# Two transformer layers with latent attention over a context and routed feed-forward

A Trainium2 kernel in raw Bass, and a series of changes to it. Each change is traced through the code, then its result is given.

The kernel merges weights in a setup phase. Each layer then runs G = 4 passes of `nc.Fori(0, G)` over groups of eight sequences. Inside a pass the tensor, scalar, vector and GpSimd engines all walk the same list `steps` from `schedule(layer)`, while the sync engine loads context and weights. The class `Regions` gives each PSUM region a "filled" and a "drained" semaphore, so that a matmul result is read before its region is used again. Other buffers are ordered by named semaphores such as x_high, x_low, dve_sum and pool_sum, and many float32 operands are split into a high and a low part for the matmuls.

## The inputs

The reference program's inputs, by name, type and shape:

~~~text
x: float32 [32, 56, 256]
ctx_512: float32 [32, 1500, 64]
L0_xattn_Wq: float32 [2048, 256]
L0_xattn_w_kc_q: float32 [16, 128, 192]
L0_xattn_w_kc_kv: float32 [16, 128, 64]
L0_xattn_W_qr: float32 [16, 192, 64]
L0_xattn_W_kr: float32 [16, 64, 64]
L0_xattn_Wo: float32 [256, 2048]
L0_ffn_gate_weight: float32 [16, 256]
L0_ffn_expert_bias: float32 [16]
L0_ffn_gate_proj: float32 [16, 128, 256]
L0_ffn_up_proj: float32 [16, 128, 256]
L0_ffn_down_proj: float32 [16, 256, 128]
L0_ffn_shared_gate: float32 [128, 256]
L0_ffn_shared_up: float32 [128, 256]
L0_ffn_shared_down: float32 [256, 128]
L1_xattn_Wq: float32 [2048, 256]
L1_xattn_w_kc_q: float32 [16, 128, 192]
L1_xattn_w_kc_kv: float32 [16, 128, 64]
L1_xattn_W_qr: float32 [16, 192, 64]
L1_xattn_W_kr: float32 [16, 64, 64]
L1_xattn_Wo: float32 [256, 2048]
L1_ffn_gate_w: float32 [8, 256]
L1_ffn_w_up: float32 [704, 256]
L1_ffn_w_gate: float32 [704, 256]
L1_ffn_w_down: float32 [256, 704]
L1_ffn_up_A: float32 [8, 16, 256]
L1_ffn_up_B: float32 [8, 704, 16]
L1_ffn_gate_A: float32 [8, 16, 256]
L1_ffn_gate_B: float32 [8, 704, 16]
L1_ffn_down_A: float32 [8, 16, 704]
L1_ffn_down_B: float32 [8, 256, 16]
~~~

## The kernel

This version passes the check below. Parts that the changes do not touch are left out, as marked.

~~~python
from contextlib import ExitStack
import concourse.bass as bass
import numpy as np
from concourse import mybir
ALU = mybir.AluOpType
ACT = mybir.ActivationFunctionType
AX = mybir.AxisListType
F32 = mybir.dt.float32
F32R = mybir.dt.float32r
B, S, L, D = 32, 56, 1500, 256
H, HK, DC, DCQ, DR = 16, 128, 64, 192, 64
BG = 8
G = B // BG
NT = BG * S
NQ = H * S
HQ = NQ // 2
LT, LP = 12, 125
LB = L // 3
KT = D // 128
HALF = DCQ // 2
NMAX = NQ // 128
NPROB = 4
POOL_TILES = 10
E0, TOP0, GRP0 = 16, 4, 4
E1, RANK = 8, 16
I0 = 128
HID = 704
MT = -(-HID // 128)
RT = NT // 112
TR = NT // RT
NEG = -3.0e38
EPS = 1e-5
WSLOT = 4
HSLOTS = (4, 6)
SPLIT_AHEAD = 2
def head_rows(t):
    return (128 * t + 127) // S
def schedule(layer):
    steps = []
    spin = [0]
    def add(kind, *key, region=None):
        steps.append((kind, key, region))
    def turn():
        spin[0] += 1
        return 3 + (spin[0] - 1) % 3
    def keys(j):
        for c in range(3):
            add("keyT", j, c, region=turn())
    def maxima(j, tiles):
        for t in tiles:
            for c in range(3):
                add("smax", j, t, c, region=turn())
# ... lines 53 to 79 left out
    add("maxneg", 0)
    add("maxT", 0, region=turn())
    last = None
    for c in range(3):
        add("kone", 0, c)
    for j in range(BG):
        for t in range(LT):
            if t == 1 and j:
                add("kone", j, 2)
            if t in (5, 9) and j + 1 < BG:
                add("kone", j + 1, t // 4 - 1)
            add("score", j, t, region=t % 2)
            if last is not None:
                add("mix", *last)
                if last[1] == LT - 1:
                    add("context", last[0])
            last = (j, t)
            if j + 1 < BG:
                if t == 0:
                    keys(j + 1)
                if 2 <= t < NMAX + 2:
                    maxima(j + 1, [t - 2])
                if t == NMAX + 2:
                    add("maxneg", j + 1)
                if t == NMAX + 3:
                    add("maxT", j + 1, region=turn())
            if t == 1 and j:
                add("norm", j - 1, region=turn())
            if t == NMAX + 3 and j + 2 < BG:
                add("rotate", j + 2)
                add("rope", j + 2)
    add("mix", *last)
    add("context", BG - 1)
    add("norm", BG - 1, region=turn())
    add("attn", region=0)
    add("mean", 1, region=2)
    add("var", 1, region=5)
    add("xsplit", 1)
    add("route", region=1)
    if layer == 0:
        for i in range(2):
            add("esplit", i)
        add("gateup", 0, region=0)
        add("cwT", region=3)
        for i in range(E0 + 1):
# ... lines 125 to 145 left out
class Regions:
    def __init__(self, steps, filled, drained):
        self.full, self.empty, self.at, self.before = filled, drained, {}, {}
        used = [0] * len(filled)
        for kind, key, region in steps:
            if region is not None:
                self.before[kind, key] = (region, used[region])
                used[region] += 1
                self.at[kind, key] = (region, used[region])
        self.used = used
    def room(self, eng, kind, *key):
        r, n = self.before[kind, key]
        if n:
            eng.wait_ge(self.empty[r], n)
    def filled(self, kind, *key):
        r, n = self.at[kind, key]
        return self.full[r], n
    def drained(self, kind, *key):
        r, n = self.at[kind, key]
        return self.empty[r], n
    def signal_filled(self, kind, *key):
        return self.full[self.at[kind, key][0]], 1
    def signal_drained(self, kind, *key):
        return self.empty[self.at[kind, key][0]], 1
def rope_tables():
    def table(n, dim):
        inv = (1.0 / 10000.0 ** (np.arange(0, dim, 2, dtype=np.float32) / np.float32(dim))).astype(np.float32)
        f = np.arange(n, dtype=np.float32)[:, None] * inv[None, :]
        return np.repeat(np.sin(f), 2, axis=-1), np.repeat(np.cos(f), 2, axis=-1)
# ... lines 175 to 177 left out
    lay = lambda a: np.tile(a.T, (1, BG))
# ... lines 179 to 182 left out
def before_masks(n):
    return np.tril(np.ones((n, n), np.float32), -1).reshape(1, n * n)
def build_program(nc, a, scratch, out, x_mid):
    top = ExitStack()
    with top:
        def sb(name, shape, dt=F32, stack=top):
            return stack.enter_context(nc.sbuf_tensor(name, shape, dt))
        wide = [top.enter_context(nc.psum_tensor(f"wide{i}", [128, 2, 512], F32)) for i in range(2)]
        single = [top.enter_context(nc.psum_tensor(f"single{i}", [128, 512], F32)) for i in range(4)]
# ... lines 192 to 205 left out
        setup_sems = {n: top.enter_context(nc.semaphore(n)) for n in s_names}
# ... lines 207 to 214 left out
        sems = {n: top.enter_context(nc.semaphore(n)) for n in group_names}
# ... lines 216 to 223 left out
            def _(sp):
                for dst, name in ((cosk, "cosk"), (sink, "sink")):
                    sp.dma_start(dst[:].rearrange("p a b -> p (a b)"), a[name]).then_inc(load, 16)
                sp.dma_start(ident[:], a["ident"]).then_inc(load, 16)
                for dst, name in ((tie4, "tie4"), (tie8, "tie8"), (tie16, "tie16"), (bias0, "bias")):
                    src = a[name]
                    sp.dma_start(dst[:], src.broadcast_to([TR, src.shape[1]])).then_inc(load, 16)
                sp.wait_ge(load, 7 * 16)
            @block.vector
            def _(dve):
                nc.vector.memset(ones[:], 1.0)
                nc.vector.memset(mean_w[:], 1.0 / D)
                nc.vector.memset(eps[:], EPS)
                nc.vector.memset(pick[:].bitcast(F32), 0.0).then_inc(setup_sems["setup_const"], 1)
                dve.wait_ge(setup_sems["setup_const"], 1)
                dve.wait_ge(load, 7 * 16)
                for r in (0, 32):
                    nc.vector.tensor_copy(pick[r:r + E0, :], ident[r:r + E0, r:r + E0])
# ... lines 242 to 252 left out
    def raw_weights(n, stack):
        buf = lambda name, shape: sb(f"{name}_raw{n}", shape, stack=stack)
        r = dict(wq=buf("wq", [128, H, D]), kcq=buf("kcq", [128, H, DCQ]), kckv=buf("kckv", [128, H, DC]),
                 wo=buf("wo", [128, H, D]), wqr=buf("wqr", [DR, H, DCQ]), wkr=buf("wkr", [DR, H, DC]))
        loads = [(r["wqr"][:], a[f"wqr{n}"]), (r["wkr"][:], a[f"wkr{n}"]),
                 (r["wq"][:], a[f"wq{n}"].rearrange("(h k) f -> k h f", k=HK)),
                 (r["kcq"][:], a[f"kcq{n}"].rearrange("h k q -> k h q")),
                 (r["kckv"][:], a[f"kckv{n}"].rearrange("h k d -> k h d")),
                 (r["wo"][:], a[f"wo{n}"].rearrange("(h k) f -> k h f", k=HK))]
        return r, loads
# ... lines 263 to 270 left out
        def place(item):
            kind, h, c = item
            if kind == "wvo":
                p = 64 * (h // (H // 2))
                return m["wvo"][p:p + DC, h % (H // 2), :], (p, p + DC), D
            rows, width = {"w2": (HALF, 2 * DC), "w1": (128, DCQ), "w1t": (HALF, D), "wabs": (128, 2 * DC)}[kind]
            return m[kind][:, c, h, :], (0, rows), width
        with nc.Block() as block:
            @block.sync
            def _(sp):
                for dst, src in loads + later:
                    sp.dma_start(dst, src).then_inc(load, 16)
                for k in range(2):
                    sp.wait_ge(copied[k], (len(items) + 1 - k) // 2)
                for dst, src in stores:
                    sp.dma_start(dst, src).then_inc(load, 16)
                sp.wait_ge(load, 16 * (len(loads) + len(later) + len(stores)))
# ... lines 288 to 312 left out
            def copies(eng, k, copy):
                for i, item in enumerate(items):
                    if i % 2 == k:
                        dst, (p, q), width = place(item)
                        eng.wait_ge(full, i + 1)
                        copy(dst, banks[i % 8][p:q, 0:width]).then_inc(copied[k], 1)
            @block.scalar
            def _(act):
                copies(act, 0, lambda dst, src: nc.scalar.activation(dst, src, ACT.Copy))
            @block.vector
            def _(dve):
                copies(dve, 1, nc.vector.tensor_copy)
# ... lines 325 to 341 left out
def run_layer(nc, layer, a, scratch, x_mid, out, sems, group_range, setup_sems, setup_range, sb, stack, region, mix_acc, c):
    n = str(layer)
    def buf(name, shape, dt=F32):
        return sb(name + n, shape, dt, stack=stack)
    def split_in_place(name, shape, where=stack):
        with ExitStack() as first_use:
            values = sb(name + "_values" + n, shape, stack=first_use)
        return values, sb(name + n, shape, F32R, stack=where)
    NE = E0 if layer == 0 else E1
    HSLOT = HSLOTS[layer]
# ... lines 352 to 354 left out
    rope_s = buf("rope_s", [LP, LT, DC])
    kv = buf("kv", [LP, 3, LT, DC])
    kparts = buf("kparts", [128, 2, L], F32R)
    kones = buf("kones", [DC + 1, L], F32R)
    ctx_raw = buf("ctx_raw", [128, 2, HQ])
    recip = buf("recip", [128, HQ])
    ctx_n = buf("ctx_n", [128, BG, HQ])
    maxpart = buf("maxpart", [128, 2, NMAX, 3])
    maxneg = buf("maxneg", [128, 2, NMAX])
    maxrow = buf("maxrow", [NMAX, 2, 128], F32R)
    x_in = buf("x_in", [128, KT, NT])
    x_cen = buf("x_cen", [128, KT, NT])
    x_std = buf("x_std", [128, NT])
    x_rstd = buf("x_rstd", [128, NT])
    x_n = buf("x_n", [128, KT, NT])
    x_sq = x_n
    x_res = buf("x_res", [128, KT, NT])
    x_high = buf("x_high", [128, KT, NT], F32R)
    x_low = buf("x_low", [128, KT, NT], F32R)
    if layer == 0:
        cosq = buf("cosq", [HALF, 2, NT])
        sinq = buf("sinq", [HALF, 2, NT])
# ... lines 377 to 392 left out
        qr = sum_pool[0:HALF, :, :].rearrange("p h (a b) -> p h a b", a=2)
        gact = buf("gact", [128, 2, NT])
        hid = buf("hid", [128, 2, NT])
        hid_high = buf("hid_high", [128, 2, NT], F32R)
        hid_low = buf("hid_low", [128, 2, NT], F32R)
        cwT = buf("cwT", [32 + E0, NT], F32R)
    else:
        sact = buf("sact", [128, 2, NT])
        hid = buf("hid", [128, 2, 2, NT])
        gate_up = buf("gate_up", [128, 2, NT])
        hsum = buf("hsum", [128, 2, NT])
        mask_rows = buf("mask_rows", [TR, 2, RT, 128])
        tokmax = buf("tokmax", [128, 2 * BG])
        tokw = buf("tokw", [TR, 2, RT])
        mask = buf("mask", [TR, 2, RT, E1])
        tokm = buf("tokm", [TR, 2, RT, E1])
    score = buf("score", [TR, RT, NE])
    rt1 = buf("rt1", [TR, RT, NE])
# ... lines 411 to 452 left out
    R = Regions(steps, [sems[f"filled_{i}"] for i in range(6)], [sems[f"drained_{i}"] for i in range(6)])
    s = sems
    def kdst(j):
        return j % 2
# ... lines 457 to 472 left out
        def _(dve):
            nc.vector.memset(kones[DC:DC + 1, :].bitcast(F32), 1.0)
    nc.all_engine_barrier(sems_to_clear=setup_range)
    with nc.Fori(0, G) as g:
        with nc.Block() as block:
            @block.sync
            def _(sp):
                def weights_of(i):
                    if i >= WSLOT:
                        sp.wait_ge(s["down_done"], i - WSLOT + 1)
                    sp.dma_start(wexp_in[:, i % WSLOT, :], a["experts"][i]).then_inc(s[f"weights_loaded_{i % WSLOT}"], 16)
                sp.dma_start(raw[:, 1, :, :].rearrange("p t d -> p (t d)"), a["ctx"][BG * g + 1]).then_inc(s["ctx_loaded_1"], 16)
                def head_weights(h):
                    source = scratch["w1" if layer == 0 else "wabs"][h]
                    sp.dma_start(w_in[:, h % HSLOT, :, :].rearrange("p k q -> p (k q)"), source).then_inc(s[f"head_loaded_{h % HSLOT}"], 16)
                def second_weights(h):
                    sp.dma_start(w2[:, h % HSLOT, :, :].rearrange("p k q -> p (k q)"), scratch["w2"][h]).then_inc(s[f"second_loaded_{h % HSLOT}"], 16)
# ... lines 490 to 527 left out
            def _(pe):
                def split_product(dst, w_hi, w_lo, x_hi, x_lo, start, stop):
                    pe.matmul(dst, w_hi, x_hi, start=start, stop=False)
                    pe.matmul(dst, w_lo, x_hi, start=False, stop=False)
                    return pe.matmul(dst, w_hi, x_lo, start=False, stop=stop)
                for kind, key, reg in steps:
# ... lines 534 to 581 left out
                    elif kind == "smax":
                        j, t, b = key
                        if b == 0:
                            pe.wait_ge(*R.drained("query", head_rows(t)))
                            if t == 0:
                                for i in range(3):
                                    pe.wait_ge(*R.drained("keyT", j, i))
                        pe.matmul(acc[:, 0:LB], qhigh[:, j, t * 128:(t + 1) * 128], kparts[:, kdst(j), b * LB:(b + 1) * LB],
                                  start=True, stop=True).then_inc(*R.signal_filled(kind, *key))
                    elif kind == "maxT":
                        j, = key
                        pe.wait_ge(s["maxneg"], j + 1)
                        pe.matmul(acc[0:NMAX, 0:128], maxneg[:, j % 2, :], c["ident"][:], start=True, stop=True)\
                            .then_inc(*R.signal_filled(kind, *key))
                    elif kind == "score":
                        j, t = key
                        if t == 0:
                            pe.wait_ge(s["shift_loaded"], 16 * (j + 1))
                            pe.wait_ge(*R.drained("query", H - 1))
                        pe.wait_ge(s["keyone"], 3 * j + t // 4 + 1)
                        cols = slice(t * LP, (t + 1) * LP)
# ... lines 603 to 609 left out
                    elif kind == "mix":
                        j, t = key
                        if t == 0 and j:
                            pe.wait_ge(s["mixed"], j)
                        if t == 0 and not j:
                            last = H - 1 if layer == 0 else max(h for h in range(H) if h % 3 == 2)
                            pe.wait_ge(*R.drained("query", last))
                        pe.wait_ge(*R.drained("score", j, t))
                        for half in range(2):
                            mm = pe.matmul(mix_acc[64 * half:64 * half + DC, 0:HQ], kv[:, j % 3, t, :],
                                           prob[:, (j * LT + t) % NPROB, half * HQ:(half + 1) * HQ], start=(t == 0), stop=(t == LT - 1))
                        mm.then_inc(s["premix"], 1)
                    elif kind == "norm":
                        j, = key
                        pe.wait_ge(s["dve_sum"], (LT - POOL_TILES) * (j + 1))
                        for half in range(2):
                            mm = pe.matmul(acc[64 * half:64 * half + DC, 0:HQ], c["ones"][0:LP, :],
                                           sum_dve[:, half * HQ:(half + 1) * HQ], start=True, stop=True)
                        mm.then_inc(*R.signal_filled(kind, *key))
                    elif kind == "attn":
                        pe.wait_ge(s["ctx_ready"], BG)
                        for m in range(KT):
                            for i in range(H // 2):
# ... lines 633 to 642 left out
                    elif kind == "gateup" and layer == 0:
                        i, = key
                        if i == 0:
                            pe.wait_ge(s["x_low"], 2)
                        pe.wait_ge(s["e_low"], i + 1)
                        for half in range(2):
# ... lines 649 to 653 left out
                    elif kind == "weight":
                        i, = key
                        if i == 1:
                            pe.wait_ge(*R.drained("cwT"))
                        pe.matmul(acc[:, 0:NT], c["pick"][:, i - 1:i].broadcast_to([32 + E0, 128]), cwT[:], start=True, stop=True)\
                            .then_inc(*R.signal_filled(kind, *key))
# ... lines 660 to 695 left out
                    elif kind == "gateup":
                        m, slot = key
                        M = min(128, HID - m * 128)
# ... lines 699 to 702 left out
                        elif slot == 0:
                            pe.wait_ge(*R.drained("gateup", m - 1, 1))
                        for half, (base, low) in enumerate((("up", "upB"), ("gate", "gateB"))):
                            dst = acc[0:M, half, 0:NT]
# ... lines 707 to 711 left out
                    elif kind == "down":
                        m, = key
                        M = min(128, HID - m * 128)
# ... lines 715 to 733 left out
            def _(act):
                for kind, key, reg in steps:
                    if reg is not None:
                        acc = region[reg]
                    if kind == "var":
                        act.wait_ge(*R.filled(kind, *key))
                        if key[0]:
                            act.wait_ge(s["rstd"], 1)
                        nc.scalar.activation(x_std[:], acc[:, 0:NT], ACT.Sqrt, bias=c["eps"][:, 0:1]).then_inc(*R.signal_drained(kind, *key))
                    elif kind == "wsplit":
                        h, = key
                        act.wait_ge(s[f"head_loaded_{h % HSLOT}"], 16 * (h // HSLOT + 1))
                        nc.scalar.activation(w_high[:, h % HSLOT, :, :], w_in[:, h % HSLOT, :, :], ACT.Copy).then_inc(s["w_high"], 1)
                    elif kind == "xsplit":
                        act.wait_ge(s["normed"], key[0] + 1)
                        nc.scalar.activation(x_high[:], x_n[:], ACT.Copy).then_inc(s["x_high"], 1)
                    elif kind == "esplit":
                        i, = key
                        act.wait_ge(s[f"weights_loaded_{i % WSLOT}"], 16 * (i // WSLOT + 1))
                        nc.scalar.activation(wexp_high[:, i % WSLOT, :], wexp_in[:, i % WSLOT, :], ACT.Copy).then_inc(s["e_high"], 1)
                    elif kind == "hidden":
                        i, = key
                        act.wait_ge(*R.drained("gateup", i))
                        if i >= 2:
                            act.wait_ge(s["down_done"], i - 1)
                        nc.scalar.activation(hid_high[:, i % 2, :], hid[:, i % 2, :], ACT.Copy).then_inc(s["hid_high"], 1)
                    elif kind == "cwT":
                        act.wait_ge(*R.filled(kind))
                        nc.scalar.activation(cwT[0:E0, :], acc[0:E0, 0:NT], ACT.Copy).then_inc(s["cw_high"], 1)
                    elif kind == "attn" and layer == 1:
                        act.wait_ge(s["ffn_loaded"], 16 * len(ffn_loads))
                        for name in split_names:
                            nc.scalar.activation(w[name + "_high"][:], w[name + "_in"][:], ACT.Copy).then_inc(s["ffn_high"], 1)
                    elif kind == "mask":
                        act.wait_ge(s["lora_in"], 3)
                        act.wait_ge(*R.drained("lora"))
                        for slot in range(2):
                            nc.scalar.activation(lora_high[:, slot, :, :], lora_in[:, slot, :, :], ACT.Copy).then_inc(s["lora_high"], 1)
                    elif kind == "keyT":
                        j, b = key
                        cols = slice(b * LB, (b + 1) * LB)
                        act.wait_ge(*R.filled(kind, *key))
                        nc.scalar.activation(kparts[0:DC, kdst(j), cols], acc[0:DC, 0:LB], ACT.Copy).then_inc(s["keyh"], 1)
                    elif kind == "kone":
                        j, b = key
                        cols = slice(b * LB, (b + 1) * LB)
                        act.wait_ge(s["keyh"], 3 * j + b + 1)
                        if j:
                            act.wait_ge(*R.filled("score", j - 1, 4 * b + 3))
                        nc.scalar.activation(kones[0:DC, cols], kparts[0:DC, kdst(j), cols].bitcast(F32), ACT.Copy).then_inc(s["keyone"], 1)
                    elif kind == "query":
                        h, = key
# ... lines 786 to 789 left out
                    elif kind == "maxT":
                        j, = key
                        act.wait_ge(*R.filled(kind, *key))
                        if j >= 2:
                            act.wait_ge(s["shift_loaded"], 16 * (j - 1))
                        nc.scalar.activation(maxrow[:, j % 2, :], acc[0:NMAX, 0:128], ACT.Copy).then_inc(*R.signal_drained(kind, *key))
                    elif kind == "score":
                        j, t = key
                        n_ = j * LT + t
                        act.wait_ge(*R.filled(kind, *key))
                        if n_ >= NPROB:
                            act.wait_ge(s["premix"], n_ - NPROB + 1)
                            jo, to = divmod(n_ - NPROB, LT)
                            if to < POOL_TILES:
                                act.wait_ge(s["pool_sum"], (POOL_TILES - 1) * jo + max(1, to))
                            else:
                                act.wait_ge(s["dve_sum"], (LT - POOL_TILES) * jo + max(1, to - POOL_TILES))
                        nc.scalar.activation(prob[:, n_ % NPROB, :].rearrange("p (a b) -> p a b", a=2), acc[0:LP, :, 0:HQ], ACT.Exp)\
                            .then_inc(*R.signal_drained(kind, *key))
                    elif kind == "context":
                        j, = key
                        act.wait_ge(s["premix"], LT * (j + 1))
                        if j >= 2:
                            act.wait_ge(s["ctx_ready"], j - 1)
                        nc.scalar.activation(ctx_raw[:, j % 2, :], mix_acc[:, 0:HQ], ACT.Copy).then_inc(s["mixed"], 1)
                    elif kind == "route" and layer == 0:
                        act.wait_ge(*R.filled(kind))
                        nc.scalar.activation(rt1[:], acc[0:TR, 0, 0:RT * NE].rearrange("p (a e) -> p a e", a=RT), ACT.Exp, scale=-1.0)\
                            .then_inc(*R.signal_drained(kind))
                    elif kind == "tokw":
                        act.wait_ge(s["tok_step"], 2)
                        nc.scalar.activation(tok[:], tok[:], ACT.Exp).then_inc(s["tok_exp"], 1)
                    elif kind == "gateup" and layer == 0:
                        i, = key
                        act.wait_ge(*R.filled(kind, *key))
                        if i >= 2:
                            act.wait_ge(*R.drained(kind, i - 2))
                        nc.scalar.activation(gact[:, i % 2, :], acc[:, 0, 0:NT], ACT.Silu).then_inc(s["gate_act"], 1)
                    elif kind == "gateup":
                        m, slot = key
                        M = min(128, HID - m * 128)
# ... lines 831 to 833 left out
                        else:
                            act.wait_ge(*R.drained(kind, *key))
                            gate_src = gate_up[0:M, 0, :]
                        if m:
# ... lines 838 to 840 left out
            def _(pool):
                for kind, key, reg in steps:
                    if kind == "wsplit":
                        h, = key
                        w_slot = w_low[:, h % HSLOT, :, :]
                        pool.wait_ge(s["w_high"], h + 1)
                        nc.gpsimd.tensor_tensor(w_slot, w_in[:, h % HSLOT, :, :], w_high[:, h % HSLOT, :, :].bitcast(F32), ALU.subtract).then_inc(s["w_low"], 1)
                    elif kind == "xsplit" and layer == 0 and key[0] == 1:
                        pool.wait_ge(s["x_high"], 2)
                        nc.gpsimd.tensor_tensor(x_low[:], x_n[:], x_high[:].bitcast(F32), ALU.subtract).then_inc(s["x_low"], 1)
                    elif kind == "esplit":
                        i, = key
                        w_slot = wexp_low[:, i % WSLOT, :]
                        pool.wait_ge(s["e_high"], i + 1)
                        nc.gpsimd.tensor_tensor(w_slot, wexp_in[:, i % WSLOT, :], wexp_high[:, i % WSLOT, :].bitcast(F32), ALU.subtract).then_inc(s["e_low"], 1)
                    elif kind == "attn" and layer == 1:
                        for i, name in enumerate(split_names):
                            pool.wait_ge(s["ffn_high"], i + 1)
                            nc.gpsimd.tensor_tensor(w[name][:], w[name + "_in"][:], w[name + "_high"][:].bitcast(F32), ALU.subtract)\
                                .then_inc(s["ffn_low"], 1)
                    elif kind == "rotate":
                        j, = key
                        if j:
                            pool.wait_ge(s["rope_done"], j)
                        if 1 <= j:
                            pool.wait_ge(s[f"ctx_loaded_{j}"], 16)
                        r = raw[:, j % 2, :, :]
                        hd = DC // 2
                        nc.gpsimd.tensor_tensor(rope_s[:, :, 0:hd], r[:, :, hd:DC], c["sink"][:, :, 0:hd], ALU.mult).then_inc(s["rope_sin"], 1)
                        nc.gpsimd.tensor_tensor(rope_s[:, :, hd:DC], r[:, :, 0:hd], c["sink"][:, :, hd:DC], ALU.mult).then_inc(s["rope_sin"], 1)
                    elif kind == "qwide":
                        h, = key
                        pool.wait_ge(s["qcos"], h + 1)
                        pool.wait_ge(*R.drained("qwide", h))
                        if h >= 2:
                            pool.wait_ge(*R.filled("query", h - 2))
                        for half in range(2):
                            nc.gpsimd.tensor_tensor(qr[:, h % 2, half, :], qa[:, h % 2, half, :], qb[:, h % 2, 1 - half, :], ALU.add)\
                                .then_inc(s["qrot"], 1)
                    elif kind == "mix":
                        j, t = key
                        if 1 <= t < POOL_TILES:
                            pool.wait_ge(*R.drained("score", j, t))
                            n_ = j * LT + t
                            dst = sum_pool[:, j % 2, :]
                            if t == 1:
                                if j >= 2:
                                    pool.wait_ge(s["dve_sum"], (LT - POOL_TILES) * (j - 1))
                                first_in = prob[:, (n_ - 1) % NPROB, :]
                            else:
                                pool.wait_ge(s["pool_sum"], (POOL_TILES - 1) * j + t - 1)
                                first_in = dst
                            nc.gpsimd.tensor_tensor(dst, first_in, prob[:, n_ % NPROB, :], ALU.add).then_inc(s["pool_sum"], 1)
                    elif kind == "gateup" and layer == 1 and key[1] == 1:
                        m, _ = key
                        M = min(128, HID - m * 128)
                        pool.wait_ge(s["hid_ready"], 2 * (m + 1))
                        if m >= 2:
                            pool.wait_ge(s["down_done"], m - 1)
                        nc.gpsimd.tensor_tensor(hsum[0:M, m % 2, :], hid[0:M, m % 2, 0, :], hid[0:M, m % 2, 1, :], ALU.add)\
                            .then_inc(s["acc_done"], 1)
            @block.vector
            def _(dve):
                V = nc.vector
                forks = [0]
                def then(ins):
                    forks[0] += 1
                    ins.then_inc(s["route_step"], 1)
                    dve.wait_ge(s["route_step"], forks[0])
                def ranks(v, groups, width, tie, dst):
                    shape = [TR, groups, width, width]
                    gt = cmp1[:, 0:groups * width * width].rearrange("p (g a b) -> p g a b", g=groups, a=width)
                    eq = cmp2[:, 0:groups * width * width].rearrange("p (g a b) -> p g a b", g=groups, a=width)
                    other = v.unsqueeze(2).broadcast_to(shape)
                    own = v.unsqueeze(3).broadcast_to(shape)
                    V.tensor_tensor(gt, other, own, ALU.is_gt)
                    then(V.tensor_tensor(eq, other, own, ALU.is_equal))
                    flat_eq = cmp2[:, 0:groups * width * width].rearrange("p (g x) -> p g x", g=groups)
                    then(V.tensor_tensor(flat_eq, flat_eq, tie[:].unsqueeze(1).broadcast_to([TR, groups, width * width]), ALU.mult))
                    then(V.tensor_tensor(gt, gt, eq, ALU.add))
                    then(V.tensor_reduce(dst, gt, AX.X, ALU.add))
                for kind, key, reg in steps:
                    if reg is not None:
                        acc = region[reg]
                    if kind == "rope":
                        j, = key
                        r = raw[:, j % 2, :, :]
                        if j:
                            dve.wait_ge(s[f"ctx_loaded_{j}"], 16)
                            dve.wait_ge(s["rope_done"], j)
                        V.tensor_tensor(rope_c[:], r, c["cosk"][:], ALU.mult).then_inc(s["rope_cos"], 1)
                        dve.wait_ge(s["rope_cos"], j + 1)
                        dve.wait_ge(s["rope_sin"], 2 * (j + 1))
                        if j >= 3:
                            dve.wait_ge(s["premix"], LT * (j - 2))
                        V.tensor_tensor(kv[:, j % 3, :, :], rope_c[:], rope_s[:], ALU.add).then_inc(s["rope_done"], 1)
                    elif kind == "mean":
                        src = x_in if key[0] == 0 else x_res
                        dve.wait_ge(*R.filled(kind, *key))
                        V.tensor_tensor(x_cen[:], src[:], acc[:, 0:NT].unsqueeze(1).broadcast_to([128, KT, NT]), ALU.subtract)\
                            .then_inc(*R.signal_drained(kind, *key))
                        dve.wait_ge(*R.drained(kind, *key))
                        if key[0]:
                            dve.wait_ge(s["x_low"], 1)
                        V.tensor_tensor(x_sq[:], x_cen[:], x_cen[:], ALU.mult).then_inc(s["squared"], 1)
                    elif kind == "var":
                        dve.wait_ge(*R.drained(kind, *key))
                        V.reciprocal(x_rstd[:], x_std[:]).then_inc(s["rstd"], 1)
                        dve.wait_ge(s["rstd"], key[0] + 1)
                        if key[0]:
                            dve.wait_ge(*R.filled("query", H - 1))
                        V.tensor_tensor(x_n[:], x_cen[:], x_rstd[:].unsqueeze(1).broadcast_to([128, KT, NT]), ALU.mult).then_inc(s["normed"], 1)
                    elif kind == "keyT":
                        j, b = key
                        cols = slice(b * LB, (b + 1) * LB)
                        dve.wait_ge(s["keyh"], 3 * j + b + 1)
                        V.tensor_tensor(kparts[DC:2 * DC, kdst(j), cols], acc[0:DC, 0:LB], kparts[0:DC, kdst(j), cols].bitcast(F32), ALU.subtract)\
                            .then_inc(*R.signal_drained(kind, *key))
                    elif kind == "xsplit":
                        if layer == 1 or key[0] == 0:
                            dve.wait_ge(s["x_high"], key[0] + 1)
                            V.tensor_tensor(x_low[:], x_n[:], x_high[:].bitcast(F32), ALU.subtract).then_inc(s["x_low"], 1)
                    elif kind == "cwT":
                        dve.wait_ge(s["cw_high"], 1)
                        V.tensor_tensor(cwT[32:32 + E0, :], acc[0:E0, 0:NT], cwT[0:E0, :].bitcast(F32), ALU.subtract).then_inc(*R.signal_drained(kind))
                    elif kind == "hidden":
                        i, = key
                        dve.wait_ge(s["hid_high"], i + 1)
                        V.tensor_tensor(hid_low[:, i % 2, :], hid[:, i % 2, :], hid_high[:, i % 2, :].bitcast(F32), ALU.subtract).then_inc(s["hid_low"], 1)
                    elif kind == "qwide":
                        h, = key
                        src = acc[0:HALF, :, 0:NT]
                        dve.wait_ge(*R.filled(kind, *key))
                        if h >= 2:
                            dve.wait_ge(s["qrot"], 2 * (h - 1))
                        V.tensor_tensor(qa[:, h % 2, :, :], src, cosq[:], ALU.mult).then_inc(s["qcos"], 1)
                        V.tensor_tensor(qb[:, h % 2, :, :], src, sinq[:], ALU.mult).then_inc(*R.signal_drained(kind, *key))
                    elif kind == "query":
                        h, = key
# ... lines 980 to 982 left out
                        V.tensor_tensor(qlow[0:DC, :, cols], src.rearrange("p (j s) -> p j s", j=BG), qhigh[0:DC, :, cols].bitcast(F32), ALU.subtract)\
                            .then_inc(*R.signal_drained(kind, *key))
                    elif kind == "smax":
                        j, t, b = key
                        dve.wait_ge(*R.filled(kind, *key))
                        V.tensor_reduce(maxpart[:, j % 2, t, b:b + 1], acc[:, 0:LB], AX.X, ALU.max).then_inc(*R.signal_drained(kind, *key))
                    elif kind == "maxneg":
                        j, = key
                        if j >= 2:
                            dve.wait_ge(*R.filled("maxT", j - 2))
                        for b in range(3):
                            dve.wait_ge(*R.drained("smax", j, NMAX - 1, b))
                        V.tensor_reduce(maxneg[:, j % 2, :], maxpart[:, j % 2, :, :], AX.X, ALU.max, negate=True).then_inc(s["maxneg"], 1)
                    elif kind == "mix":
                        j, t = key
                        if t > POOL_TILES:
                            n_ = j * LT + t
                            dve.wait_ge(*R.drained("score", j, t))
                            dst = sum_dve[:]
                            if t == POOL_TILES + 1:
                                if j:
                                    dve.wait_ge(*R.filled("norm", j - 1))
                                first_in = prob[:, (n_ - 1) % NPROB, :]
                            else:
                                dve.wait_ge(s["dve_sum"], (LT - POOL_TILES) * j + t - POOL_TILES - 1)
                                first_in = dst
                            V.tensor_tensor(dst, first_in, prob[:, n_ % NPROB, :], ALU.add).then_inc(s["dve_sum"], 1)
                    elif kind == "context":
                        j, = key
                        dve.wait_ge(s["dve_sum"], (LT - POOL_TILES) * (j + 1) - 1)
                        dve.wait_ge(s["pool_sum"], (POOL_TILES - 1) * (j + 1))
                        V.tensor_tensor(sum_dve[:], sum_dve[:], sum_pool[:, j % 2, :], ALU.add).then_inc(s["dve_sum"], 1)
                    elif kind == "norm":
                        j, = key
                        dve.wait_ge(*R.filled(kind, *key))
                        if j:
                            dve.wait_ge(s["ctx_ready"], j)
                        V.reciprocal(recip[:], acc[:, 0:HQ]).then_inc(*R.signal_drained(kind, *key))
                        dve.wait_ge(*R.drained(kind, *key))
                        dve.wait_ge(s["mixed"], j + 1)
                        V.tensor_tensor(ctx_n[:, j, :], ctx_raw[:, j % 2, :], recip[:], ALU.mult).then_inc(s["ctx_ready"], 1)
                    elif kind == "attn":
                        dve.wait_ge(*R.filled(kind, *key))
                        V.tensor_tensor(x_res[:], acc[:, :, 0:NT], x_in[:], ALU.add).then_inc(*R.signal_drained(kind, *key))
                    elif kind == "route" and layer == 0:
                        then(V.memset(cwT[:].bitcast(F32), 0.0))
                        dve.wait_ge(*R.drained(kind))
                        then(V.tensor_scalar(rt2[:], rt1[:], 1.0, None, ALU.add))
                        then(V.reciprocal(score[:], rt2[:]))
# ... lines 1032 to 1051 left out
                        then(V.tensor_tensor(rt4[:], rt4[:], rs2[:].unsqueeze(2).broadcast_to([TR, RT, NE]), ALU.mult))
                        V.tensor_scalar(cw[:], rt4[:], 2.5, None, ALU.mult).then_inc(s["routed"], 1)
                    elif kind == "route":
                        dve.wait_ge(*R.filled(kind))
                        V.tensor_copy(score[:], acc[0:TR, 0, 0:RT * NE].rearrange("p (a e) -> p a e", a=RT)).then_inc(*R.signal_drained(kind))
                        dve.wait_ge(*R.drained(kind))
                        ranks(score[:], RT, NE, c["tie8"], rt1[:])
                        for slot in range(2):
# ... lines 1060 to 1106 left out
                    elif kind == "gateup":
                        m, slot = key
                        M = min(128, HID - m * 128)
# ... lines 1110 to 1140 left out
def kernel(**inputs):
    import concourse.bacc as bacc
    from concourse.bass_utils import run_bass_kernel_spmd
    def arr(x):
        return np.ascontiguousarray(np.asarray(x))
# ... lines 1146 to 1163 left out
    def expert(gate, up, down):
        parts = [m.T.reshape(KT, 128, I0).transpose(1, 0, 2).reshape(128, KT * I0) for m in (gate, up)]
        return np.concatenate(parts + [down.T], axis=1)
# ... lines 1167 to 1179 left out
    for name, v in d.items():
        arrays["in_" + name] = np.ascontiguousarray(v)
        aps[name] = nc.dram_tensor("in_" + name, v.shape, mybir.dt.from_np(v.dtype), kind="ExternalInput").ap()
    out = nc.dram_tensor("out_x", [G, 128, KT, NT], F32, kind="ExternalOutput").ap()
    x_mid = nc.dram_tensor("x_mid", [G + 1, 128, KT, NT], F32).ap()
    scratch = {name: nc.dram_tensor(name + "_merged", shape, F32).ap() for name, shape in (
# ... lines 1186 to 1191 left out
~~~

## The check

Each version is built for the chip and then run in the instruction-level simulator with its race detector on. The run must end, and the outputs must be finite and agree with the reference within bounds. A version can fail by a data race (a PSUM bank conflict among them), a semaphore race, a deadlock, NaN or inf, wrong values, a read of memory that it has not written, or a refusal by the build. The simulator fills memory that was never written with NaN and refuses most reads of bytes that still belong to an earlier tile.

## Change 1, to the kernel above

~~~diff
--- before.py
+++ after.py
@@ -845,9 +845,6 @@
                         w_slot = w_low[:, h % HSLOT, :, :]
                         pool.wait_ge(s["w_high"], h + 1)
                         nc.gpsimd.tensor_tensor(w_slot, w_in[:, h % HSLOT, :, :], w_high[:, h % HSLOT, :, :].bitcast(F32), ALU.subtract).then_inc(s["w_low"], 1)
-                    elif kind == "xsplit" and layer == 0 and key[0] == 1:
-                        pool.wait_ge(s["x_high"], 2)
-                        nc.gpsimd.tensor_tensor(x_low[:], x_n[:], x_high[:].bitcast(F32), ALU.subtract).then_inc(s["x_low"], 1)
                     elif kind == "esplit":
                         i, = key
                         w_slot = wexp_low[:, i % WSLOT, :]
@@ -940,8 +937,6 @@
                         V.tensor_tensor(x_cen[:], src[:], acc[:, 0:NT].unsqueeze(1).broadcast_to([128, KT, NT]), ALU.subtract)\
                             .then_inc(*R.signal_drained(kind, *key))
                         dve.wait_ge(*R.drained(kind, *key))
-                        if key[0]:
-                            dve.wait_ge(s["x_low"], 1)
                         V.tensor_tensor(x_sq[:], x_cen[:], x_cen[:], ALU.mult).then_inc(s["squared"], 1)
                     elif kind == "var":
                         dve.wait_ge(*R.drained(kind, *key))
@@ -957,9 +952,8 @@
                         V.tensor_tensor(kparts[DC:2 * DC, kdst(j), cols], acc[0:DC, 0:LB], kparts[0:DC, kdst(j), cols].bitcast(F32), ALU.subtract)\
                             .then_inc(*R.signal_drained(kind, *key))
                     elif kind == "xsplit":
-                        if layer == 1 or key[0] == 0:
-                            dve.wait_ge(s["x_high"], key[0] + 1)
-                            V.tensor_tensor(x_low[:], x_n[:], x_high[:].bitcast(F32), ALU.subtract).then_inc(s["x_low"], 1)
+                        dve.wait_ge(s["x_high"], key[0] + 1)
+                        V.tensor_tensor(x_low[:], x_n[:], x_high[:].bitcast(F32), ALU.subtract).then_inc(s["x_low"], 1)
                     elif kind == "cwT":
                         dve.wait_ge(s["cw_high"], 1)
                         V.tensor_tensor(cwT[32:32 + E0, :], acc[0:E0, 0:NT], cwT[0:E0, :].bitcast(F32), ALU.subtract).then_inc(*R.signal_drained(kind))
~~~

The second x_low subtraction of layer 0 moves from GpSimd to the vector engine, and "mean" no longer waits on x_low. Two things are to be checked: whether the reads of x_n behind x_high and x_low are finished before "mean" writes x_sq over x_n, and whether the second write of x_low follows the tensor engine's last "query"-side read and brings x_low to 2 for "gateup".

`x_sq = x_n` makes the second "mean" overwrite the first normalised x_n. In "xsplit" 0 the scalar engine copies x_n to x_high and the vector engine subtracts into x_low. The vector engine passes `dve.wait_ge(s["x_high"], key[0] + 1)`, a count of 1, before subtracting, so the copy is over. The subtraction precedes "mean" in the vector engine's strict FIFO queue, and `dve.wait_ge(*R.drained(kind, *key))` waits for a later instruction of that pipeline. Both reads end before the squares are written.

The second subtraction needs x_high at 2, hence normed at 2, hence "var" 1. That step waits through the scalar engine's Sqrt for the "var" matmul, which stands behind "attn" in `steps`. The Trainium skill's page "TensorE: Matmul & The Clock Gate" says that MATMULs complete in program order, so the query-side reads of x_low are over.

The two subtractions bring x_low to 2, which `pe.wait_ge(s["x_low"], 2)` needs. The scalar copy behind x_high needs only normed, raised by the vector engine's preceding step, so no circle forms.

Verdict: it passes the check.

Result: the version passed the check.

## Change 2, to the kernel above

~~~diff
--- before.py
+++ after.py
@@ -940,8 +940,6 @@
                         V.tensor_tensor(x_cen[:], src[:], acc[:, 0:NT].unsqueeze(1).broadcast_to([128, KT, NT]), ALU.subtract)\
                             .then_inc(*R.signal_drained(kind, *key))
                         dve.wait_ge(*R.drained(kind, *key))
-                        if key[0]:
-                            dve.wait_ge(s["x_low"], 1)
                         V.tensor_tensor(x_sq[:], x_cen[:], x_cen[:], ALU.mult).then_inc(s["squared"], 1)
                     elif kind == "var":
                         dve.wait_ge(*R.drained(kind, *key))
~~~

The vector engine's wait on x_low before the second "mean" writes x_sq is removed, with x_sq still naming x_n. Two things are to be checked: whether the vector engine's own earlier subtraction into x_low has finished reading x_n by the time x_sq is written, and whether the scalar engine's x_high copy of x_n is ordered before that write by a remaining wait.

The condition `if layer == 1 or key[0] == 0` puts "xsplit" 0 on the vector engine in both layers, and that subtraction is what raises x_low to 1. The deleted wait therefore asked for the vector engine's own earlier increment. The queue is strict FIFO, and the Trainium skill's page "VectorE: DVE Perf Modes" describes a pipeline flush after each vector op. Behind the subtraction the same queue also runs the x_cen subtraction of "mean" 1, and `dve.wait_ge(*R.drained(kind, *key))` waits for that later instruction to complete. The reads of x_n for x_low are over when the squares are written.

The scalar engine's copy of x_n carries `.then_inc(s["x_high"], 1)` on the copy itself. The vector engine's "xsplit" 0 still has `dve.wait_ge(s["x_high"], key[0] + 1)`, a count of 1, and the queue cannot reach "mean" 1 without passing it. That orders the copy before the write.

In layer 0 GpSimd reads x_n only for key 1. It waits for x_high at 2, which needs normed at 2 from "var" 1, a step behind the squares.

Verdict: it passes the check.

Result: the version passed the check.

## Change 3, on top of change 1

~~~diff
--- before.py
+++ after.py
@@ -742,7 +742,7 @@
                         nc.scalar.activation(x_std[:], acc[:, 0:NT], ACT.Sqrt, bias=c["eps"][:, 0:1]).then_inc(*R.signal_drained(kind, *key))
                     elif kind == "wsplit":
                         h, = key
-                        act.wait_ge(s[f"head_loaded_{h % HSLOT}"], 16 * (h // HSLOT + 1))
+                        act.wait_ge(s[f"head_loaded_{h % HSLOT}"], (32, 16)[layer] * (h // HSLOT + 1))
                         nc.scalar.activation(w_high[:, h % HSLOT, :, :], w_in[:, h % HSLOT, :, :], ACT.Copy).then_inc(s["w_high"], 1)
                     elif kind == "xsplit":
                         act.wait_ge(s["normed"], key[0] + 1)
~~~

The scalar engine's "wsplit" wait on head_loaded now counts 32 per use of a slot in layer 0 and stays at 16 in layer 1. Two things are to be checked: whether the loads issued before each layer 0 "wsplit" can raise its head_loaded semaphore by 32 per use, and whether a w_in slot is reloaded only after the split of its previous head has read it.

HSLOT is HSLOTS[0] = 4 in layer 0, so "wsplit" for head 0 now waits for head_loaded_0 at 32. `head_weights(h)` is one DMA over the whole slot `w_in[:, h % HSLOT, :, :]` and raises the semaphore by 16. After head 0's load the count is 16. The missing 16 must come from a further load into slot 0, that of head 4.

In the version it starts from, the scalar engine reads slot 0 once the count is 16. A further load into that slot that was not ordered behind this read would be a data race, and that version passes the race detector. Head 4's load is therefore held until the split of head 0 has read the slot.

The circle is closed. The split of head 0 waits for 32, the count stands at 16, the next 16 waits for head 4's load, and that load waits for the split of head 0. The w_high semaphore stays at 0, so GpSimd's `pool.wait_ge(s["w_high"], h + 1)` parks at 1, and the scalar engine's FIFO queue holds everything behind the parked copy.

Verdict: it deadlocks.

Result: the version deadlocked.

~~~text
DeadlockException: Deadlock detected!
simulate(): machine quiescent with 41 timeline(s) still parked — deadlock:
  core 0 I-1230: parked on DeviceAcquire { device: Engine { engine: PE, component: WAIT_STAGE }, role: OTHER, parts: DeviceParts { mask: 65535, mode: 0 } }
  core 0 I-1230: parked on SemWait { wait: SyncWait { sync_type: semaphore, id: 143, ant_name: Some("rope_done"), wait_mode: sem_ge_imm, wait_value: Some(1), wait_reg: None }, receive_overhead_ns: 29 }
  core 0 I-1231: parked on DeviceAcquire { device: Engine { engine: PE, component: WAIT_STAGE }, role: OTHER, parts: DeviceParts { mask: 65535, mode: 0 } }
  core 0 I-1232: parked on DeviceAcquire { device: Engine { engine: PE, component: WAIT_STAGE }, role: OTHER, parts: DeviceParts { mask: 65535, mode: 0 } }
[cut]
~~~
